# A change to a kernel

A Trainium2 kernel in raw Bass. Each change is traced through the code before it is run; then its result is given, and at the end why.

## The inputs

From the reference program:

~~~python
kernel_name = 'mk_sandwich_d1_jaxref_r2_dba93c'
_drawn_inputs = setup_inputs
def setup_inputs(seed: int=0):
    np.random.seed(seed)
    _w = jnp.asarray
    def _L0_attn_setup():
        import math
        import jax, jax.numpy as jnp
        import numpy as np
        B, S, D, H = (2, 1024, 512, 16)
        HD = D // H
        key = jax.random.key(seed)
        k1, k2, k3 = jax.random.split(key, 3)
        h = jax.random.normal(k1, (B, S, D), dtype=jnp.float32)
        Wqvk = jax.random.normal(k2, (D, 3 * D), dtype=jnp.float32) * (1.0 / math.sqrt(D))
        Wo = jax.random.normal(k3, (D, D), dtype=jnp.float32) * (1.0 / math.sqrt(D))
        return {'h': h, 'Wqvk': Wqvk, 'Wo': Wo}
    _L0_attn_in = _L0_attn_setup()
    def _L0_ffn_setup():
        import jax, jax.numpy as jnp
        import numpy as np
        B, S, D_MODEL, D_FF = (4, 1024, 512, 2048)
        def _quantum_transform(hidden, theta, w_real, w_imag):
            imag = w_imag * jnp.sin(theta + hidden * 0.1)
            quantum_phase = jnp.cos(theta) * w_real + jnp.sin(theta) * w_imag
            return hidden + quantum_phase * imag * 0.1
        key = jax.random.key(seed)
        ks = jax.random.split(key, 8)
        return {'x': jax.random.normal(ks[0], (B, S, D_MODEL), dtype=jnp.float32), 'W1': jax.random.normal(ks[1], (D_MODEL, D_FF), dtype=jnp.float32) * (1.0 / np.sqrt(D_MODEL)), 'b1': jnp.zeros((D_FF,), dtype=jnp.float32), 'quantum_phases': jax.random.normal(ks[2], (D_FF,), dtype=jnp.float32) * (2.0 * np.pi), 'quantum_weights_real': jax.random.normal(ks[3], (D_FF,), dtype=jnp.float32) * 0.1, 'quantum_weights_imag': jax.random.normal(ks[4], (D_FF,), dtype=jnp.float32) * 0.1, 'W2': jax.random.normal(ks[5], (D_FF, D_MODEL), dtype=jnp.float32) * (1.0 / np.sqrt(D_FF)), 'b2': jnp.zeros((D_MODEL,), dtype=jnp.float32)}
    _L0_ffn_in = _L0_ffn_setup()
    _d = {'L0_attn_h': _L0_attn_in['h'], 'L0_attn_Wqvk': _L0_attn_in['Wqvk'], 'L0_attn_Wo': _L0_attn_in['Wo'], 'L0_ffn_W1': _L0_ffn_in['W1'], 'L0_ffn_b1': _L0_ffn_in['b1'], 'L0_ffn_quantum_phases': _L0_ffn_in['quantum_phases'], 'L0_ffn_quantum_weights_real': _L0_ffn_in['quantum_weights_real'], 'L0_ffn_quantum_weights_imag': _L0_ffn_in['quantum_weights_imag'], 'L0_ffn_W2': _L0_ffn_in['W2'], 'L0_ffn_b2': _L0_ffn_in['b2']}
    _x0 = _d['L0_attn_h']
    _d['L0_attn_h'] = jax.random.normal(jax.random.fold_in(jax.random.key(seed), 1), (8, 1024, 512), dtype=_x0.dtype)
    del _x0
    return _d
def setup_inputs(seed=0):
    import zlib
    import numpy as np
    out = dict(_drawn_inputs(seed))
    spreads = {'L0_ffn_b1': (0.0, 0.1), 'L0_ffn_b2': (0.0, 0.1)}
    factors = {'L0_ffn_quantum_phases': 8.0,
     'L0_ffn_quantum_weights_real': 39.4,
     'L0_ffn_quantum_weights_imag': 8.0}
    for name, (base, spread) in spreads.items():
        noise = np.random.default_rng([zlib.crc32(name.encode()), seed]).standard_normal(out[name].shape)
        drawn = base * np.exp(spread * noise) if base else spread * noise
        out[name] = jnp.asarray(drawn.astype(out[name].dtype))
    for name, factor in factors.items():
        out[name] = (out[name] * factor).astype(out[name].dtype)
    return out
~~~

## The kernel

This version passes the check below. Parts that the changes do not touch are left out, as marked.

~~~python
import math
from contextlib import ExitStack
from dataclasses import dataclass
import concourse.bass as bass
from concourse import mybir
F32 = mybir.dt.float32
F32R = mybir.dt.float32r
BF16 = mybir.dt.bfloat16
F16 = mybir.dt.float16
I32 = mybir.dt.int32
ALU = mybir.AluOpType
ACT = mybir.ActivationFunctionType
AX_X = mybir.AxisListType.X
P = 128
BATCH, SEQ, D = 8, 1024, 512
# ... lines 16 to 37 left out
def power_of_two_steps(dve, then, amax, top, top_turned, row, top_row, top_spread, spread, pow2, scale):
# ... lines 39 to 43 left out
    then(dve.tensor_scalar(pow2.bitcast(I32), pow2.bitcast(I32), EXPONENT, None, ALU.bitwise_and))
# ... lines 45 to 64 left out
def identity_matrix(pool, tile, sem, before=0):
    pool.memset(tile, 0.0).then_inc(sem, 1)
    pool.wait_ge(sem, before + 1)
    pool.affine_select(out=tile, in_=tile, compare_op=ALU.not_equal, fill=1.0, base=0,
                       pattern=[[-1, P]], channel_multiplier=1).then_inc(sem, 1)
QT = SEQ // P
QC = 256
TQ = QC // P
NC = SEQ // QC
STEPS = [(c, j) for c in range(NC) for j in range(TQ * (c + 1))]
NS = len(STEPS)
SPLIT_OF = [sum(1 for cc, jj in STEPS[:k] if jj >= TQ * cc or jj % 2) for k in range(NS)]
SPLITS = SPLIT_OF[-1] + 1
LAST_OF_C = [max(k for k, (c, _j) in enumerate(STEPS) if c == cc) for cc in range(NC)]
UNITS = GROUPS
def score_pieces():
    out = []
    for i in range(QT):
        for half in range(i // TPC + 1):
            n = min((i + 1) * P - half * CH, CH)
            per = CH // n
            out += [(i, half, list(range(h, h + per)), n) for h in range(0, HPG, per)]
    return out
LAG = 6
TURN_AT = [k + LAG + 2 for k in LAST_OF_C]
PIECES = score_pieces()
PIECES_AT = dict(enumerate((3, 3, 3, 3, 2, 2, 1, 2, 2, 3, 2, 2, 3, 2, 2, 3)))
MAX_AT = 17
V_FREE_AT = LAG + 1
Q_FREE_AT = LAST_OF_C[CH // QC - 1] + 1
K_FREE_AT = max(k for k, (_c, j) in enumerate(STEPS) if j < TPC) + 1
# ... lines 96 to 104 stand in the diff
KQ = 3 * HD
KM = KQ + 2
MS = 2.0 ** 14
class Feed:
    def __init__(self, nc, ctx):
        def sb(name, shape, dt=F32):
            return ctx.enter_context(nc.sbuf_tensor("s_" + name, shape, dt))
        def sem(name):
            return ctx.enter_context(nc.semaphore("s_" + name))
        self.xin = sb("x", [P, 2, TPC, D])
        self.xh = sb("xh", [P, TPC, 2, D], F16)
        self.xT = sb("xT", [P, 2, KT, CH], F16)
        self.w1 = sb("w1", [P, 2, KT, FF // 4], F16)
        self.w2 = sb("w2", [P, 2, NF // 4, D], F16)
        self.b2s = sb("b2", [P, D])
        self.stats = sb("stats", [P, 2, TPC, 6])
        self.seen = sb("seen", [P, 1])
        self.mv = sb("mv", [P, 2, TPC, 2])
        self.ve = sb("ve", [P, 2, TPC])
        self.rstd = sb("rstd", [P, 2, TPC])
        self.half = sb("half", [P, TPC])
        self.eps = sb("eps", [P, 2, TPC])
        self.const, self.b2_loaded, self.w1_loaded, self.w2_loaded = (sem(n) for n in (
            "const", "b2_loaded", "w1_loaded", "w2_loaded"))
        self.x_loaded = [sem(f"x_loaded{e}") for e in range(2)]
        self.stats_done, self.mv_done, self.ve_done, self.rstd_done = (sem(n) for n in (
            "stats_done", "mv_done", "ve_done", "rstd_done"))
        self.normed, self.x_hi, self.x_lo, self.turning = (sem(n) for n in ("normed", "x_hi", "x_lo", "turning"))
        self.xT_loaded = [sem(f"xT_loaded{e}") for e in range(2)]
# ... lines 134 to 141 left out
def row_statistics(dve, feed, number, which, src):
    for t in range(TPC):
        last = dve.bn_stats(feed.stats[:, which, t, :], src[:, t, :])
    last.then_inc(feed.stats_done, 1)
    dve.wait_ge(feed.stats_done, number + 1)
    dve.tensor_copy(feed.seen[:, :], feed.stats[:, which, 0, 0:1])
    for t in range(TPC):
        last = dve.bn_aggr(feed.mv[:, which, t, :], feed.stats[:, which, t, :])
    last.then_inc(feed.mv_done, 1)
def scale_rows(dve, feed, number, which, dst, src, done):
    dve.wait_ge(feed.rstd_done, number + 1)
    for t in range(TPC):
        last = dve.tensor_scalar(dst[:, t, :], src[:, t, :], feed.mv[:, which, t, 0:1],
                                 feed.rstd[:, which, t:t + 1], ALU.subtract, ALU.mult)
    last.then_inc(done, 1)
def deviations(pool, feed, number, which):
    pool.wait_ge(feed.mv_done, number + 1)
    pool.tensor_tensor(feed.ve[:, which], feed.mv[:, which, :, 1], feed.eps[:, which, :], ALU.add
                       ).then_inc(feed.ve_done, 1)
    pool.wait_ge(feed.ve_done, number + 1)
    pool.tensor_tensor(feed.rstd[:, which], feed.ve[:, which], feed.half[:, :], ALU.pow).then_inc(feed.rstd_done, 1)
class Units:
    def __init__(self, nc, ctx):
        def sb(name, shape, dt=F32):
            return ctx.enter_context(nc.sbuf_tensor("u_" + name, shape, dt))
        def sem(name):
            return ctx.enter_context(nc.semaphore("u_" + name))
        self.qp = [sb(f"qp{b}", [KM, HPG, SEQ], F16) for b in range(2)]
        self.kp = [sb(f"kp{b}", [KM, HPG, SEQ], F16) for b in range(2)]
        self.vt = sb("vt", [P, 2, QT, HPG * VH], F16)
        self.xr = sb("xr", [P, 2, D])
        self.ident = sb("ident", [P, P])
        self.identb, self.mask_q, self.mask_k = (sb(n, [P, P], BF16) for n in ("identb", "mask_q", "mask_k"))
        self.mx = sb("mx", [P, HPG, QT])
        self.mx2 = sb("mx2", [P, HPG, QT - TPC, 2])
        self.nm = sb("nm", [HPG * QT, 2, P], F16)
        self.const = sem("const")
# ... lines 179 to 194 left out
def load_x(sp, units, x_v, i, t):
    sp.dma_start(units.xr[:, t % 2, :], x_v[i, t]).then_inc(units.xr_loaded[t % 2], 16)
# ... lines 197 to 211 left out
def turn_maxima(pe, units, out):
    return pe.transpose(out[0:HPG * QT, 0:P], units.mx[:, :, :].rearrange("p h i -> p (h i)"), units.ident[:, :])
def piece_maximum(dve, units, src, m, number):
# ... lines 215 to 219 left out
    if m == len(PIECES) - 1:
        dve.wait_ge(units.released, number)
        dve.tensor_reduce(units.mx[:, :, TPC:QT], units.mx2[:, :, :, :], AX_X, ALU.max).then_inc(units.max_ready, 1)
def negative_maxima(dve, units, src, v):
    dve.tensor_scalar(units.nm[:, 0, :], src[0:HPG * QT, 0:P], -1 / MS, None, ALU.mult).then_inc(units.nm_hi, 1)
    dve.wait_ge(units.nm_hi, v + 1)
    dve.scalar_tensor_tensor(units.nm[:, 1, :], src[0:HPG * QT, 0:P], -1 / MS, units.nm[:, 0, :], ALU.mult,
                             ALU.subtract).then_inc(units.released, 1)
def qkv_phase(nc, x, w_qvk, w_o, w1, w2, vectors, weights, units, qk_parts, v_parts):
# ... lines 229 to 231 left out
    STAGE = 4
# ... lines 233 to 248 left out
    with ctx:
        def sb(name, shape, dt=F32):
            return ctx.enter_context(nc.sbuf_tensor(name, shape, dt))
        def sem(name):
            return ctx.enter_context(nc.semaphore("q_" + name))
# ... lines 254 to 260 left out
        mv = sb("q_mv", [P, 2, TPC, 2])
        ve = sb("q_ve", [P, 2, TPC])
        rstd = sb("q_rstd", [P, 2, TPC])
        half = sb("q_half", [P, TPC])
        eps = sb("q_eps", [P, TPC])
# ... lines 266 to 273 left out
        stage = sb("q_stage", [P, STAGE, 2, CH], F16)
# ... lines 275 to 289 left out
        const, vec_step = sem("const"), sem("vec_step")
        top_turned, top_spread = sem("top_turned"), sem("top_spread")
        x_loaded = [sem(f"x_loaded{e}") for e in range(2)]
        stats_done, mv_done, normed = sem("stats_done"), sem("mv_done"), sem("normed")
# ... lines 294 to 297 left out
        stored = [sem(f"stored{n}") for n in range(STAGE)]
# ... lines 299 to 320 left out
        with nc.Block() as block:
            @block.sync
            def _(sp):
# ... lines 324 to 330 left out
                def turns(n, e, m):
                    if m == QK - 3:
                        turn(n + 1, 1 - e, 0)
                    elif m == QK - 2:
                        turn(n + 1, 1 - e, 1)
                    elif m == QK - 1:
                        turn(n + 1, 1 - e, 2)
                        turn(n + 1, 1 - e, 3)
                def store(i, e):
                    n = 2 * i + e
                    for m in range(QK):
                        sp.wait_ge(out_lo, MM * n + m + 1 + MM)
                        sp.dma_start(qk_parts[i, m].rearrange("l p t -> p l t")[:, :, e * CH:(e + 1) * CH],
                                     stage[:, m % STAGE]).then_inc(stored[m % STAGE], 16)
# ... lines 345 to 348 left out
                def load_piece(job):
                    if SLOTS <= job < PIECES_W + SLOTS:
                        sp.wait_ge(piece_max, job - SLOTS + 1)
                    elif job >= PIECES_W + SLOTS:
# ... lines 353 to 358 left out
                    elif piece <= KT:
# ... lines 360 to 377 left out
                def store_peeled(i, e):
                    n = 2 * i + e
                    for m in range(QK):
                        sp.wait_ge(out_lo, MM * n + m + 1 + MM)
                        sp.dma_start(qk_parts[i, m].rearrange("l p t -> p l t")[:, :, e * CH:(e + 1) * CH],
                                     stage[:, m % STAGE]).then_inc(stored[m % STAGE], 16)
# ... lines 384 to 398 left out
                def first_units(part):
                    if part == 0:
                        for s in stored:
# ... lines 402 to 406 left out
                    elif part == 2:
# ... lines 408 to 412 left out
                for s in (*stored, v_stored):
# ... lines 414 to 442 left out
                for s in stored:
# ... lines 444 to 447 left out
            def _(pool):
                def rstd_of(n, e):
                    pool.wait_ge(mv_done, n + 1)
                    pool.tensor_tensor(ve[:, e], mv[:, e, :, 1], eps[:, :], ALU.add).then_inc(ve_done, 1)
                    pool.wait_ge(ve_done, 2 * n + 1)
                    pool.tensor_tensor(ve[:, e], ve[:, e], half[:, :], ALU.pow).then_inc(ve_done, 1)
                    pool.wait_ge(ve_done, 2 * n + 2)
                    pool.tensor_tensor(rstd[:, e], ve[:, e], xs[:, :], ALU.mult).then_inc(rstd_done, 1)
                pool.memset(half[:, :], -0.5).then_inc(const, 1)
                pool.memset(xs[:, :], XS).then_inc(const, 1)
                pool.memset(eps[:, :], EPS).then_inc(const, 1)
                identity_matrix(pool, ident[:, :], const, 3)
                pool.memset(ones[:, :], 1.0).then_inc(const, 1)
                pool.memset(limits[:, :, :], 0.0)
                pool.memset(weights.wo_eps, EPS).then_inc(const, 1)
                pool.wait_ge(const, 7)
# ... lines 464 to 467 left out
                pool.memset(vstage[:, :, :, 0, HD:VF], 1.0).then_inc(const, 1)
                pool.memset(vstage[:, :, :, 1:VP, HD:VF], 0.0).then_inc(const, 1)
                pool.memset(units.identb[:, :], 0.0).then_inc(units.const, 1)
                pool.memset(units.mask_q[:, :], 0.0).then_inc(units.const, 1)
                pool.memset(units.mask_k[:, :], 0.0).then_inc(units.const, 1)
                pool.wait_ge(units.const, 3)
                pool.affine_select(out=units.identb[:, :], in_=units.identb[:, :], compare_op=ALU.not_equal, fill=1.0,
                                   base=0, pattern=[[-1, P]], channel_multiplier=1).then_inc(units.const, 1)
                pool.affine_select(out=units.mask_q[:, :], in_=units.mask_q[:, :], compare_op=ALU.is_ge, fill=MASKED,
                                   base=0, pattern=[[-1, P]], channel_multiplier=1).then_inc(units.const, 1)
                pool.affine_select(out=units.mask_k[:, :], in_=units.mask_k[:, :], compare_op=ALU.is_ge, fill=MASKED,
                                   base=0, pattern=[[1, P]], channel_multiplier=-1).then_inc(units.const, 1)
                for b in range(2):
                    pool.wait_ge(units.const, 6 + b)
                    pool.memset(units.kp[b][KQ:KM, :, :], MS).then_inc(units.const, 1)
                pool.wait_ge(units.const, 8)
# ... lines 484 to 488 left out
            def _(dve):
                steps = [0]
                def then(ins):
                    steps[0] += 1
                    ins.then_inc(vec_step, 1)
                    dve.wait_ge(vec_step, steps[0])
                def ln_stats(n, e, turn):
# ... lines 496 to 498 left out
                    last.then_inc(stats_done, 1)
                    dve.wait_ge(stats_done, n + 1)
                    dve.tensor_copy(seen[:, 0:1], stats[:, e, 0, 0:1])
                    for t in range(TPC):
                        last = dve.bn_aggr(mv[:, e, t, :], stats[:, e, t, :])
                    last.then_inc(mv_done, 1)
                def ln_apply(n, e):
                    dve.wait_ge(rstd_done, n + 1)
                    for t in range(TPC):
                        last = dve.tensor_scalar(xin[:, e, t, :], xin[:, e, t, :], mv[:, e, t, 0:1],
# ... lines 509 to 540 left out
                def first_maxima(items):
                    for at, (what, piece) in items:
# ... lines 543 to 549 left out
                def reduce_angles():
                    then(dve.tensor_scalar(turns, th, 1 / TWO_PI, ROUND, ALU.mult, ALU.add))
                    then(dve.tensor_scalar(turns, turns, -ROUND, None, ALU.add))
                    then(dve.scalar_tensor_tensor(thr, turns, -C1, th, ALU.mult, ALU.add))
                    then(dve.scalar_tensor_tensor(thr, turns, -C2, thr, ALU.mult, ALU.add))
                    then(dve.scalar_tensor_tensor(thr, turns, -C3, thr, ALU.mult, ALU.add))
                    then(dve.tensor_scalar(sin_a, thr, PI_IN, -PI_IN, ALU.min, ALU.max))
                    then(dve.tensor_scalar(cos_a, thr, math.pi / 2, None, ALU.add))
                    then(dve.tensor_scalar(over, cos_a, PI_IN, -TWO_PI, ALU.is_gt, ALU.mult))
                    then(dve.tensor_tensor(cos_a, cos_a, over, ALU.add))
                    then(dve.tensor_scalar(cos_a, cos_a, PI_IN, -PI_IN, ALU.min, ALU.max))
                def coefficients():
                    turn0, coef = weights.turn0, weights.coef
                    then(dve.scalar_tensor_tensor(turn0, bias, SLOPE, thr, ALU.mult, ALU.add))
# ... lines 564 to 567 left out
                    then(dve.tensor_tensor(cos_t, cos_t, sin_t, ALU.add))
# ... lines 569 to 576 left out
                def scales():
                    dve.wait_ge(tops_loaded, 16)
                    then(dve.tensor_reduce(pow2[:, :], all_tops[:, :, :].rearrange("p q w -> p w q"), AX_X, ALU.max))
                    then(dve.tensor_scalar(pow2[:, :].bitcast(I32), pow2[:, :].bitcast(I32), EXPONENT, None,
# ... lines 581 to 598 left out
                def centre(job):
                    rows = slot(job).rearrange("p (k d) -> p k d", k=KT)
                    dve.wait_ge(piece_loaded[job % SLOTS], 16 * (job // SLOTS + 1))
                    if job == 0:
                        dve.tensor_reduce(row_mean[:, :], rows, AX_X, ALU.add).then_inc(centred, 1)
# ... lines 604 to 659 left out
            def _(act):
# ... lines 661 to 665 left out
                def chunk(i, e, last):
                    n = 2 * i + e
                    for kind, m in SCHED:
# ... lines 669 to 673 left out
                        if m < QK:
                            act.wait_ge(stored[m % STAGE], 16 * (2 * n + m // STAGE) + START)
# ... lines 676 to 716 left out
            def _(pe):
# ... lines 718 to 742 left out
                def first_item(at, what, piece):
                    if at == 0:
                        pe.wait_ge(units.const, 8)
# ... lines 746 to 763 left out
                                first_item(at, what, piece)
                pe.wait_ge(vec_step, KT + 1)
                pe.wait_ge(const, 7)
                pe.transpose(pt[0:1, 0, 0:P], top[:, :], ident[:, :]).then_inc(top_turned, 1)
                pe.wait_ge(vec_step, KT + 2)
                pe.matmul(pt[:, 1, 0:2], ones[:, :], top_row[:, :].to_broadcast([1, 2]), start=True, stop=True
                          ).then_inc(top_spread, 1)
                pe.wait_ge(vec_loaded, 64)
                pe.transpose(pt[:, 0, P:P + 4 * NF], vec_rows[:, :], ident[0:4 * NF, 0:4 * NF]).then_inc(vec_turned, 1)
                pe.wait_ge(const, 9)
                first_outputs()
                chunk(0, 0, True)
                chunk(0, 1, False)
                for n in range(NCH - 2 * PEELED, NCH):
                    chunk(n // 2, n % 2, False)
class Stage:
    def __init__(self, before, this, after):
        self.before, self.this, self.after = before, this, after
        self.wo_at = (WO_AT if after else WO_AT_LAST, WO_AT if this else WO_AT_LAST)
        self.slots = [(u, k) for u in range(UNITS if this else 1) for k in range(NS if this else TAIL)]
        self.work = self.shared_work()
    def earlier(self, u, k, lag):
        s = u * NS + k - lag
        if s < 0:
            return (s // NS, s % NS) if self.before else None
        return (s // NS, s % NS) if self.this else None
    def tiles(self, u, k, lag):
        s = u * NS + k - lag
        for m, (this, before) in enumerate(zip(*self.wo_at)):
            if s == this + (UNITS - 1) * NS and self.this:
# ... lines 794 to 799 stand in the diff
            if self.this and (u < UNITS - 1 or self.after):
                n = sum(PIECES_AT.get(kk, 0) for kk in range(k))
                out += [(u, k, "piece", u + 1, m) for m in range(n, n + PIECES_AT.get(k, 0))]
                if k == MAX_AT:
                    out.append((u, k, "max", u + 1, 0))
            for c, at in enumerate(TURN_AT):
                e = self.earlier(u, k, at)
                if e and e[1] == 0:
                    out.append((u, k, "turn", e[0], c))
        return out
    def at(self, u, k):
        return [(n, what, unit, m) for n, (uu, kk, what, unit, m) in enumerate(self.work) if (uu, kk) == (u, k)]
FIRST, MIDDLE, LAST, DRAIN = Stage(False, True, True), Stage(True, True, True), Stage(True, True, False), \
    Stage(True, False, False)
def work_before(i, stage):
    if stage is FIRST:
        return len(AHEAD)
    n = len(AHEAD) + len(FIRST.work) - len(MIDDLE.work)
    if stage is DRAIN:
        n += len(LAST.work) - len(MIDDLE.work)
    return n + len(MIDDLE.work) * i
assert len(MIDDLE.work) % 2 == 0
def wait(engine, sem, count):
    if not (isinstance(count, int) and count <= 0):
        engine.wait_ge(sem, count)
def attention_phase(nc, x, weights, units, feed, qk_parts, v_parts, x1, b2):
    PR, HR, YR = 10, 10, TPC
# ... lines 827 to 833 stand in the diff
            return ctx.enter_context(nc.sbuf_tensor("a_" + name, shape, dt))
        def ps(name, shape):
            return ctx.enter_context(nc.psum_tensor("a_" + name, shape, F32))
        def sem(name):
            return ctx.enter_context(nc.semaphore("a_" + name))
        wo, exp_scale, eps = weights.wo, weights.exp_scale, weights.wo_eps
        qp, kp, vt, xr = units.qp, units.kp, units.vt, units.xr
        ident, identb, mask_k = units.ident, units.identb, units.mask_k
        prob = sb("prob", [P, PR, HPG, QC])
        prob_hi = sb("prob_hi", [P, HR, HPG, QC], F16)
        prob_lo = sb("prob_lo", [P, HR, HPG, QC], F16)
        lift = sb("lift", [P, 1])
        rden = sb("rden", [P, TQ, HPG])
        o = sb("o", [P, 2, TQ, P])
        oT = sb("oT", [P, 2, GROUPS + 1, SEQ], F16)
# ... lines 849 to 856 stand in the diff
        acc = ps("acc", [P, CH])
        pwo = ps("pwo", [P, D])
        const = sem("const")
        qk_loaded, v_loaded, xr_loaded = units.qk_loaded, units.v_loaded, units.xr_loaded
        work_done, released = units.work_done, units.released
        max_ready, nm_stored = units.max_ready, units.nm_stored
# ... lines 863 to 869 stand in the diff
        rows = prob[:, ROWS_IN % PR:ROWS_IN % PR + 2].rearrange("p s h q -> p (s h q)").rearrange(
            "p (t d) -> p t d", d=D)
        def projected(t, stage_of_tile):
            if stage_of_tile is DRAIN and t in OWN_BANK:
                bank = OWN_BANK[t]
                return pst[:, bank // 2, bank % 2 * 2:bank % 2 * 2 + 2, :].rearrange("p h q -> p (h q)")
            return pwo[:, :]
        def in_last(stage, u, k, slot):
            return (stage is LAST and (u, k) == (UNITS - 1, slot)) or (stage is DRAIN and k == slot - NS)
        with nc.Block() as block:
            def first_query(k):
                c, j = STEPS[k]
                return P * max(0, j - TQ * c)
            def halves_at(k):
                c, j = STEPS[k]
                if j >= TQ * c:
                    return 1
                return 2 * (j % 2)
            def turned_group(g, batch_parity):
                return GROUPS if g == 0 and batch_parity else g
            def run_all(engine, run):
                run(0, FIRST, 0)
                with engine.Fori(0, BATCH // 2 - 1) as pair:
                    run(2 * pair + 1, MIDDLE, 1)
                    run(2 * pair + 2, MIDDLE, 0)
                run(BATCH - 1, LAST, 1)
                run(BATCH, DRAIN, 0)
            @block.sync
            def _(sp):
                x1_v = x1.rearrange("b (t p) d -> b t p d", p=P)
                def run(i, stage, parity):
                    for u, k in stage.slots:
                        v = UNITS * i + u
                        if k == 0 and stage.this and (u < UNITS - 1 or stage.after) and not (stage is FIRST and u == 0):
                            sp.wait_ge(st_done, NS * v)
                            load_qk(sp, units, qk_parts, i, u + 1, 1, True)
                            load_qk(sp, units, qk_parts, i, u + 1, 1, False)
                        if k == V_FREE_AT and stage.this and (u < UNITS - 1 or stage.after) and \
                                not (stage is FIRST and u == 0):
                            sp.wait_ge(pv_done, NS * v)
                            load_v(sp, units, v_parts, i, u + 1)
                        if k == Q_FREE_AT and stage.this and (u < UNITS - 2 or stage.after):
                            sp.wait_ge(st_done, NS * v + Q_FREE_AT)
                            load_qk(sp, units, qk_parts, i, u + 2, 0, True)
# ... lines 914 to 920 stand in the diff
                                load_x(sp, units, x_v, i + b, t + 2)
                            elif stage is not DRAIN:
                                load_x(sp, units, x_v, i + b + 1, t + 2 - QT)
                        if in_last(stage, u, k, FEED_LOAD):
                            for s in y_stored:
                                sp.wait_ge(s, 16 * QT // YR)
                            load_rows(sp, feed, x1[2:BATCH + 2].rearrange("b (c t p) d -> (b c) p t d", p=P, t=TPC), 0, 0)
                            for n in range(KT):
                                sp.dma_start(feed.w1[:, :, n, :], weights.parts[n][:, :, 0:FF // 4]
                                             ).then_inc(feed.w1_loaded, 16)
                            sp.dma_start(feed.w2[:, :, :, :], weights.parts[KT].rearrange("p a (k d) -> p a k d", d=D)
                                         ).then_inc(feed.w2_loaded, 16)
                            sp.dma_start(feed.b2s[:, :], b2.rearrange("(o d) -> o d", o=1).broadcast_to([P, D])
                                         ).then_inc(feed.b2_loaded, 16)
                        if in_last(stage, u, k, FEED_HALVES):
                            for t in range(TPC):
                                turn_rows(sp, feed, feed.xT, 0, 0, t)
                        if k == MAX_AT:
                            for at, what, unit, _m in stage.at(u, k):
                                if what == "max":
                                    sp.wait_ge(released, work_before(i, stage) + at + 1)
                                    store_max(sp, units, unit % 2)
                run_all(sp, run)
            @block.tensor
            def _(pe):
                def shared(i, at, before, what, unit, m, stage):
                    bank = (work_before(0, stage) + at) % 2
                    wait(pe, released, before + at - 1)
                    if what == "piece":
# ... lines 950 to 953 left out
                    elif what == "max":
# ... lines 955 to 961 left out
                def project(i, before, b, t, g, stage, parity):
                    n = QT * (i + b) + t
                    if g == 0 and stage is DRAIN and t in OWN_BANK:
                        pe.wait_ge(exp_done, NS * UNITS * BATCH)
                    elif g == 0 and stage is DRAIN and t > max(OWN_BANK):
                        wait(pe, y_done, n + min(OWN_BANK) - t)
                    elif g == 0:
# ... lines 969 to 974 left out
                    for w, a in PASSES:
                        last = pe.matmul(projected(t, stage), oT[:, a, held, t * P:(t + 1) * P], wo[:, w, g, :],
# ... lines 977 to 980 left out
                def scores(i, u, k, heads):
                    c, j = STEPS[k]
                    b, slot, v, off = u % 2, k % 2, UNITS * i + u, first_query(k)
                    if heads[0] == 0:
                        if k == 0:
                            pe.wait_ge(nm_stored, 32 * v + 32)
                        wait(pe, exp_done, NS * v + k - 1)
# ... lines 988 to 1020 left out
                def run(i, stage, parity):
                    before = work_before(i, stage)
                    for u, k in stage.slots:
                        e = stage.earlier(u, k, LAG)
                        items = stage.at(u, k)
                        for part in range(PARTS):
                            if part < 2 and stage.this:
# ... lines 1028 to 1030 left out
                            for at, what, unit, m in (items[part:part + 1] if part < PARTS - 1 else items[part:]):
                                shared(i, at, before, what, unit, m, stage)
                        for part in range(2):
                            for b, t in stage.tiles(u, k, part):
# ... lines 1035 to 1038 left out
            def _(act):
                def exponentials(i, u, k):
                    v, off = UNITS * i + u, first_query(k)
                    wait(act, lo_done, SPLITS * (v + (k - PR) // NS) + SPLIT_OF[(k - PR) % NS] + 1)
                    act.wait_ge(st_done, NS * v + k + 1)
                    act.activation(prob[:, k % PR, :, off:QC], pst[:, k % 2, :, off:QC], ACT.Exp, scale=exp_scale,
                                   bias=lift[:, :]).then_inc(exp_done, 1)
                def high(i, u, k):
                    v, off, steps = UNITS * i + u, first_query(k), halves_at(k)
                    if not steps:
                        return
                    first = k - steps + 1
                    act.wait_ge(exp_done, NS * v + k + 1)
                    wait(act, pv_done, NS * v + k - HR + 1)
                    act.activation(prob_hi[:, first % HR:first % HR + steps, :, off:QC],
                                   prob[:, first % PR:first % PR + steps, :, off:QC], ACT.Copy).then_inc(hi_done, 1)
                def run(i, stage, parity):
                    for u, k in stage.slots:
                        if stage.this:
# ... lines 1058 to 1066 left out
                act.wait_ge(const, CONST)
                run_all(act, run)
            @block.vector
            def _(dve):
                def maxima(i, at, before, what, unit, m, bank):
                    dve.wait_ge(work_done, before + at + 1)
                    if what == "piece":
                        piece_maximum(dve, units, pw[:, bank], m, before + at + 1)
                    else:
                        v = UNITS * i + unit
                        wait(dve, nm_stored, 32 * v)
                        negative_maxima(dve, units, pw[:, bank], v)
                def normalise(i, u, c):
                    n = NC * (UNITS * i + u) + c
                    sums = acc[:, 0:TQ * HPG * VF].rearrange("p (t h f) -> p t h f", t=TQ, f=VF)
                    dve.wait_ge(pv_done, NS * (UNITS * i + u) + LAST_OF_C[c] + 1)
                    dve.reciprocal(rden[:, :, :], sums[:, :, :, HD]).then_inc(rden_done, 1)
                    dve.wait_ge(rden_done, n + 1)
                    dve.tensor_tensor(o[:, c % 2].rearrange("p t (h f) -> p t h f", f=HD), sums[:, :, :, 0:HD],
                                      rden[:, :, :].unsqueeze(3).to_broadcast([P, TQ, HPG, HD]), ALU.mult
                                      ).then_inc(o_done, 1)
                def turned(i, u, c, at, before, bank, parity):
                    cols, held = slice(c * QC, (c + 1) * QC), turned_group(u % UNITS, parity)
                    dve.wait_ge(work_done, before + at + 1)
                    dve.tensor_copy(oT[:, 0, held, cols], pw[:, bank, 0:QC]).then_inc(oT_hi, 1)
                    dve.wait_ge(oT_hi, NC * (UNITS * i + u) + c + 1)
                    dve.tensor_tensor(oT[:, 1, held, cols], pw[:, bank, 0:QC],
                                      oT[:, 0, held, cols], ALU.subtract).then_inc(released, 1)
                def wo_stats(i, t, stage):
                    s, n = t % YR, QT * i + t
                    dve.wait_ge(wo_done, n + 1)
                    dve.bn_stats(stats[:, s, :], projected(t, stage)).then_inc(stats_done, 1)
# ... lines 1099 to 1111 stand in the diff
                        turned(i, unit, m, at, before, bank, parity)
                    else:
                        maxima(i, at, before, what, unit, m, bank)
                def run(i, stage, parity):
                    before = work_before(i, stage)
# ... lines 1117 to 1129 stand in the diff
                        if in_last(stage, u, k, FEED_SCALE):
                            dve.wait_ge(lo_done, SPLITS * (UNITS * BATCH - 1) + SPLIT_OF[ROWS_IN + 1] + 1)
                            scale_rows(dve, feed, 0, 1, rows, feed.xin[:, 0], feed.normed)
                        if in_last(stage, u, k, FEED_HALVES):
                            for t in range(TPC):
                                dve.wait_ge(feed.x_hi, t + 1)
                                dve.scalar_tensor_tensor(feed.xh[:, t, 1, :], rows[:, t, :], XS, feed.xh[:, t, 0, :],
                                                         ALU.mult, ALU.subtract).then_inc(feed.x_lo, 1)
                run_all(dve, run)
            @block.gpsimd
            def _(pool):
                def low(i, u, k):
                    v, off, steps = UNITS * i + u, first_query(k), halves_at(k)
                    if not steps:
                        return
                    first = k - steps + 1
                    pool.wait_ge(hi_done, SPLITS * v + SPLIT_OF[k] + 1)
                    pool.tensor_tensor(prob_lo[:, first % HR:first % HR + steps, :, off:QC],
# ... lines 1148 to 1159 stand in the diff
                        if e:
# ... lines 1161 to 1174 stand in the diff
    ROUND = 1.5 * 2 ** 23
    HB = 4
    AR = 2
    LAG = 2
    QF = NF // 4
    READ_AT, POST_AT = 2, (3, 5)
    STATS_AT, APPLY_AT = 7, 9
    HALVES_AT = {10: 0, 11: 1, 12: 2, 13: 3}
    ctx = ExitStack()
    with ctx:
        def sb(name, shape, dt=F32):
            return ctx.enter_context(nc.sbuf_tensor("f_" + name, shape, dt))
        def sem(name):
            return ctx.enter_context(nc.semaphore("f_" + name))
        w1s = sb("w1", [P, 2, KT, FF - QF * P], F16)
        w2s = sb("w2", [P, 2, NF - QF, D], F16)
        xh, xin, b2s = feed.xh, feed.xin, feed.b2s
        xT = [feed.xT, sb("xT", [P, 2, KT, CH], F16)]
        work = sb("work", [P, TPC, D])
        act_r = sb("act", [P, AR, 2, CH], F16)
        hidden_work = sb("hidden_work", [P, 4, CH])
        arg = hidden_work[:, 0:2]
        whole = hidden_work[:, 2:4]
        vec, coef, turn0, fold = weights.vec, weights.coef, weights.turn0, weights.fold
        stats, seen, mv, ve, rstd, half, eps = (feed.stats, feed.seen, feed.mv, feed.ve, feed.rstd, feed.half,
                                                feed.eps)
        ph = ctx.enter_context(nc.psum_tensor("f_ph", [P, HB, CH], F32))
        py = ctx.enter_context(nc.psum_tensor("f_py", [P, TPC, D], F32))
        w1_loaded = [feed.w1_loaded] + [sem(f"w1_loaded{n}") for n in range(1, 4)]
# ... lines 1204 to 1206 left out
        stats_done, mv_done, ve_done, rstd_done = feed.stats_done, feed.mv_done, feed.ve_done, feed.rstd_done
# ... lines 1208 to 1224 left out
        with nc.Block() as block:
            @block.sync
            def _(sp):
# ... lines 1228 to 1247 left out
                for s in feed.x1_stored:
                    sp.wait_ge(s, 16 * BATCH * QT // TPC)
# ... lines 1250 to 1265 left out
            def _(pool):
# ... lines 1267 to 1273 left out
                for t in range(TPC):
                    number = 2 * NCH - 1 + t
                    pool.wait_ge(mv_done, number + 1)
                    pool.tensor_tensor(ve[:, 0, t:t + 1], mv[:, 0, t, 1:2], eps[:, 0, t:t + 1], ALU.add
                                       ).then_inc(ve_done, 1)
                    pool.wait_ge(ve_done, number + 1)
                    pool.tensor_tensor(rstd[:, 0, t:t + 1], ve[:, 0, t:t + 1], half[:, t:t + 1], ALU.pow
                                       ).then_inc(rstd_done, 1)
            @block.vector
            def _(dve):
# ... lines 1284 to 1291 left out
                def post_read(n):
                    for t in range(TPC):
                        dve.wait_ge(w2_done, TPC * n + t + 1 + START)
                        dve.tensor_tensor(work[:, t, :], py[:, t, :], b2s[:, :], ALU.add).then_inc(y_read, 1)
# ... lines 1296 to 1298 left out
                def post_residual(n, e, number):
                    scale(number, 0, work, work, y_normed)
                    dve.wait_ge(y_normed, n + 1)
                    dve.tensor_tensor(work[:, :, :], work[:, :, :], xin[:, e], ALU.add).then_inc(y_final, 1)
                def last_rows(n, e):
                    number = 2 * n + 1
                    for t in range(TPC):
                        dve.wait_ge(w2_done, TPC * n + t + 1 + START)
                        dve.tensor_tensor(work[:, t, :], py[:, t, :], b2s[:, :], ALU.add).then_inc(y_read, 1)
                        dve.wait_ge(y_read, TPC * n + t + 1 + START)
                        dve.bn_stats(stats[:, 0, t, :], work[:, t, :]).then_inc(stats_done, 1)
                        dve.wait_ge(stats_done, number + t + 1)
                        dve.tensor_copy(seen[:, :], stats[:, 0, t, 0:1])
                        dve.bn_aggr(mv[:, 0, t, :], stats[:, 0, t, :]).then_inc(mv_done, 1)
# ... lines 1313 to 1315 left out
                def last_row(n, e, t):
                    dve.wait_ge(rstd_done, 2 * n + t + 2)
                    dve.tensor_scalar(work[:, t, :], work[:, t, :], mv[:, 0, t, 0:1], rstd[:, 0, t:t + 1],
                                      ALU.subtract, ALU.mult).then_inc(y_normed, 1)
                    dve.wait_ge(y_normed, n + t + 1)
                    dve.tensor_tensor(work[:, t, :], work[:, t, :], xin[:, e, t, :], ALU.add).then_inc(y_final, 1)
# ... lines 1322 to 1325 left out
                def chunk(i, e, first, last):
                    n = 2 * i + e
                    number = 2 * n
                    for f in range(NF):
# ... lines 1330 to 1334 left out
                        dve.tensor_scalar(whole[:, s, :], arg[:, s, :], ROUND, -ROUND, ALU.add, ALU.add
# ... lines 1336 to 1342 left out
                        dve.scalar_tensor_tensor(whole[:, s, :], arg[:, s, :], coef[:, f:f + 1], ph[:, f % HB, :],
                                                 ALU.mult, ALU.add).then_inc(q_done, 1)
# ... lines 1345 to 1357 left out
                steps = [0]
                def then(ins):
                    steps[0] += 1
                    ins.then_inc(vec_step, 1)
                    dve.wait_ge(vec_step, steps[0])
                for s in (q_done, y_read, act_lo):
                    dve.sem_inc(s, START)
                dve.wait_ge(feed.const, 2)
                then(dve.tensor_scalar(eps[:, 0, :], eps[:, 0, :], fold[:, 3:4], None, ALU.mult))
# ... lines 1367 to 1379 left out
            def _(act):
# ... lines 1381 to 1385 left out
                def activate(n, f, F, s, r):
# ... lines 1387 to 1391 left out
                    elif f == 0:
# ... lines 1393 to 1397 left out
                def chunk(i, e, first, last):
                    n = 2 * i + e
                    for f in range(NF):
# ... lines 1401 to 1409 left out
                        elif not first:
# ... lines 1411 to 1424 left out
            def _(pe):
# ... lines 1426 to 1457 left out
                def chunk(i, e, first, last):
                    n = 2 * i + e
                    for f in range(NF):
# ... lines 1461 to 1465 left out
                        elif not first:
# ... lines 1467 to 1484 left out
        def sb(name, shape, dt=F32):
            return ctx.enter_context(nc.sbuf_tensor("w_" + name, shape, dt))
# ... lines 1487 to 1515 left out
~~~

## The check

Each version is built for the chip and then run in the instruction-level simulator with its race detector on. The run must end, and the outputs must be finite and agree with the reference within bounds. A version can fail by a data race, a semaphore race, a deadlock, NaN or inf, wrong values, a read of memory that it has not written, or a refusal by the build. The simulator fills memory that was never written with NaN and refuses most reads of bytes that still belong to an earlier tile.

## Change 1, to the kernel above

~~~diff
--- before.py
+++ after.py
@@ -96,9 +96,13 @@
 WO_AT = list(range(10, 10 + 8 * QT, 8))
 WO_AT_LAST = [10, 15, 20, 21, 25, 26, 28, 29]
 OWN_BANK = {3: 0, 4: 1, 5: 2, 6: 3}
-WO_STATS, WO_SMALL, WO_OUT, WO_STORE = 2, 2, 4, 5
+WO_STATS, WO_OUT, WO_STORE = 2, 6, 7
+LAST_OUT, LAST_STORE = 3, 4
+ROOT_STEPS = 8
+ROOT_AT = {(2, 1): (0,), (3, 0): (1,), (3, 1): (2,), (4, 0): (3,), (4, 1): (4,), (5, 0): (5,), (5, 1): (6,), (6, 0): (7,)}
+ROOT_BITS, ROOT_NEAR, ROOT_GAIN = 0x5F1FFFF9, 2.38924456, 0.703952253
 assert all(TURN_AT[t // TQ] < at < 2 * NS + TURN_AT[t // TQ] for t, at in enumerate(WO_AT))
-TAIL = WO_AT_LAST[-1] + WO_STORE + 1 - NS
+TAIL = WO_AT_LAST[-1] + LAST_STORE + 1 - NS
 assert sum(PIECES_AT.values()) == len(PIECES)
 FIRST_OF_SECOND = next(m for m, (i, _half, _heads, _n) in enumerate(PIECES) if i >= TPC)
 AHEAD = [("piece", m) for m in range(len(PIECES))] + [("max", 0)]
@@ -794,6 +798,8 @@
                 yield 0, m
             if s == before - NS and self.before:
                 yield -1, m
+    def last_batch(self, b):
+        return (b == 0 and self.this and not self.after) or not self.this
     def shared_work(self):
         out = []
         for u, k in self.slots:
@@ -827,7 +833,7 @@
     FEED_LOAD, FEED_STATS, FEED_SCALE, FEED_HALVES = 2, 14, 18, 22
     ROWS_IN = 10
     LIFT = 8 * math.log(2)
-    CONST = 2
+    CONST = 1
     ctx = ExitStack()
     with ctx:
         def sb(name, shape, dt=F32):
@@ -849,8 +855,7 @@
         stats = sb("stats", [P, YR, 6])
         seen = sb("seen", [P, 1])
         mv = sb("mv", [P, YR, 2])
-        small = sb("small", [P, YR, 2])
-        half = sb("half", [P, 1])
+        root = sb("root", [P, ROOT_STEPS])
         y = feed.xin[:, 1]
         pw = ps("pw", [P, 2, CH])
         pst = ps("pst", [P, 2, HPG, QC])
@@ -863,7 +868,7 @@
         st_done, exp_done, hi_done = sem("st_done"), sem("exp_done"), sem("hi_done")
         lo_done, pv_done = sem("lo_done"), sem("pv_done")
         rden_done, o_done, oT_hi = sem("rden_done"), sem("o_done"), sem("oT_hi")
-        stats_done, mv_done, small_done = sem("stats_done"), sem("mv_done"), sem("small_done")
+        stats_done, mv_done, root_step = sem("stats_done"), sem("mv_done"), sem("root_step")
         wo_done, y_done = sem("wo_done"), sem("y_done")
         y_stored = feed.x1_stored
         x_v = x.rearrange("b (t p) d -> b t p d", p=P)
@@ -914,7 +919,9 @@
                         if k == K_FREE_AT and stage.this and (u < UNITS - 2 or stage.after):
                             sp.wait_ge(st_done, NS * v + K_FREE_AT)
                             load_qk(sp, units, qk_parts, i, u + 2, 0, False)
-                        for b, t in stage.tiles(u, k, WO_STORE):
+                        stored = [(b, t) for b, t in stage.tiles(u, k, WO_STORE) if not stage.last_batch(b)]
+                        stored += [(b, t) for b, t in stage.tiles(u, k, LAST_STORE) if stage.last_batch(b)]
+                        for b, t in stored:
                             sp.wait_ge(y_done, QT * (i + b) + t + 1)
                             sp.dma_start(x1_v[i + b + 2, t], y[:, t % YR, :]).then_inc(y_stored[t % YR], 16)
                             if t + 2 < QT:
@@ -1099,13 +1106,45 @@
                     dve.wait_ge(stats_done, n + 1)
                     dve.tensor_copy(seen[:, :], stats[:, s, 0:1])
                     dve.bn_aggr(mv[:, s, :], stats[:, s, :]).then_inc(mv_done, 1)
+                def wo_root(i, t, step):
+                    n = QT * i + t
+                    v, y0, h0, y1, h1, slope, bow, y = (root[:, c:c + 1] for c in range(ROOT_STEPS))
+                    g2 = ROOT_GAIN * ROOT_GAIN
+                    if step == 0:
+                        dve.wait_ge(mv_done, n + 1)
+                        dve.tensor_tensor(v, mv[:, t % YR, 1:2], eps, ALU.add).then_inc(root_step, 1)
+                        return
+                    dve.wait_ge(root_step, ROOT_STEPS * n + step)
+                    if step == 1:
+                        dve.tensor_scalar(y0.bitcast(I32), v.bitcast(I32), -0.5, float(ROOT_BITS), ALU.mult, ALU.add
+                                          ).then_inc(root_step, 1)
+                    elif step == 2:
+                        dve.scalar_tensor_tensor(h0, y0, v, y0, ALU.mult, ALU.mult).then_inc(root_step, 1)
+                    elif step == 3:
+                        dve.scalar_tensor_tensor(y1, h0, -ROOT_NEAR, y0, ALU.add, ALU.mult).then_inc(root_step, 1)
+                    elif step == 4:
+                        dve.scalar_tensor_tensor(h1, y1, v, y1, ALU.mult, ALU.mult).then_inc(root_step, 1)
+                    elif step == 5:
+                        dve.tensor_scalar(slope, h1, -ROOT_GAIN * g2 * g2 * 3 / 8, ROOT_GAIN * g2 * 10 / 8, ALU.mult,
+                                          ALU.add).then_inc(root_step, 1)
+                    elif step == 6:
+                        dve.tensor_tensor(bow, slope, h1, ALU.mult).then_inc(root_step, 1)
+                    else:
+                        dve.scalar_tensor_tensor(y, bow, -ROOT_GAIN * 15 / 8, y1, ALU.add, ALU.mult
+                                                 ).then_inc(root_step, 1)
                 def wo_out(i, t, stage):
                     s, n = t % YR, QT * i + t
-                    dve.wait_ge(small_done, 2 * n + 2)
+                    dve.wait_ge(root_step, ROOT_STEPS * (n + 1))
                     dve.wait_ge(xr_loaded[t % 2], 16 * (QT // 2 * i + t // 2 + 1))
                     wait(dve, y_stored[s], 16 * (QT // YR * i + t // YR))
-                    dve.scalar_tensor_tensor(y[:, s, :], projected(t, stage), small[:, s, 1:2], xr[:, t % 2, :], ALU.mult,
+                    dve.scalar_tensor_tensor(y[:, s, :], projected(t, stage), root[:, ROOT_STEPS - 1:ROOT_STEPS], xr[:, t % 2, :], ALU.mult,
                                              ALU.add).then_inc(y_done, 1)
+                def roots(i, stage, u, k, late):
+                    for (lag, end), steps in ROOT_AT.items():
+                        for b, t in stage.tiles(u, k, lag):
+                            if end == late and not stage.last_batch(b):
+                                for step in steps:
+                                    wo_root(i + b, t, step)
                 def shared(i, at, before, what, unit, m, stage, parity):
                     bank = (work_before(0, stage) + at) % 2
                     if what == "turn":
@@ -1117,13 +1156,22 @@
                     for u, k in stage.slots:
                         for b, t in stage.tiles(u, k, WO_STATS):
                             wo_stats(i + b, t, stage)
+                            if stage.last_batch(b):
+                                for step in range(ROOT_STEPS):
+                                    wo_root(i + b, t, step)
+                        roots(i, stage, u, k, 0)
                         for at, what, unit, m in stage.at(u, k):
                             shared(i, at, before, what, unit, m, stage, parity)
                         e = stage.earlier(u, k, LAG)
                         if e and e[1] in LAST_OF_C:
                             normalise(i, e[0], STEPS[e[1]][0])
+                        roots(i, stage, u, k, 1)
                         for b, t in stage.tiles(u, k, WO_OUT):
-                            wo_out(i + b, t, stage)
+                            if not stage.last_batch(b):
+                                wo_out(i + b, t, stage)
+                        for b, t in stage.tiles(u, k, LAST_OUT):
+                            if stage.last_batch(b):
+                                wo_out(i + b, t, stage)
                         if in_last(stage, u, k, FEED_STATS):
                             dve.wait_ge(feed.x_loaded[0], 16)
                             row_statistics(dve, feed, 0, 1, feed.xin[:, 0])
@@ -1148,12 +1196,6 @@
                                        prob[:, first % PR:first % PR + steps, :, off:QC],
                                        prob_hi[:, first % HR:first % HR + steps, :, off:QC], ALU.subtract
                                        ).then_inc(lo_done, 1)
-                def wo_small(i, t):
-                    n, s = QT * i + t, t % YR
-                    pool.wait_ge(mv_done, n + 1)
-                    pool.tensor_tensor(small[:, s, 0:1], mv[:, s, 1:2], eps, ALU.add).then_inc(small_done, 1)
-                    pool.wait_ge(small_done, 2 * n + 1)
-                    pool.tensor_tensor(small[:, s, 1:2], small[:, s, 0:1], half[:, :], ALU.pow).then_inc(small_done, 1)
                 def run(i, stage, parity):
                     for u, k in stage.slots:
                         e = stage.earlier(u, k, 1)
@@ -1161,14 +1203,10 @@
                             low(i, *e)
                         if in_last(stage, u, k, FEED_STATS + 1):
                             deviations(pool, feed, 0, 1)
-                        for b, t in stage.tiles(u, k, WO_SMALL):
-                            wo_small(i + b, t)
                 pool.memset(feed.half[:, :], -0.5).then_inc(feed.const, 1)
                 pool.memset(feed.eps[:, :, :], EPS).then_inc(feed.const, 1)
                 pool.wait_ge(feed.const, 2)
-                pool.memset(half[:, :], -0.5).then_inc(const, 1)
                 pool.memset(lift[:, :], LIFT).then_inc(const, 1)
-                pool.wait_ge(const, 2)
                 run_all(pool, run)
 def ffn_phase(nc, x1, weights, feed, out):
     TURN = 6.283185
~~~

### Trace

1. The hunks, in order.
 - Constants: `WO_OUT` 4 to 6 and `WO_STORE` 5 to 7. `LAST_OUT, LAST_STORE = 3, 4`, `ROOT_STEPS`, `ROOT_AT` and the root constants are new. `TAIL` now uses `LAST_STORE`.
 - `Stage.last_batch` is new.
 - `CONST` 2 to 1.
 - Buffers: `small` and `half` go; `root` `[P, 8]` arrives, one copy.
 - Semaphores: `small_done` becomes `root_step`.
 - SP: stores use two lags.
 - DVE: `wo_root`, `roots`, new `wo_out` operands and a new order in `run`.
 - Pool: `wo_small`, its call and the `half` memset go.

2. Constants by hand. `QT`=8, `NC`=4, `TQ`=2, so `NS`=2+4+6+8=20 and `LAST_OF_C`=[1,5,11,19]. `WO_AT`=10,18,...,66. `TAIL`=29+4+1-20=14, so DRAIN runs k=0..13. The last store is at 29+4=33, which is DRAIN k=13, the last slot. `FEED_HALVES`=22 falls on k=2. The range covers everything.

3. `last_batch`. For LAST, b=0 gives true and b=-1 gives false. DRAIN gives true. FIRST and MIDDLE give false. Batch 7's tiles run in LAST and DRAIN on `WO_AT_LAST`, the others on `WO_AT`. The `stored` list keeps tile order, because batch 6's tiles in LAST end at slot 66-20+7=53, before batch 7's first at 60+10. This closes.

4. `CONST`. Only the `lift` memset still increments `const`, once, and ACT waits `CONST`=1 before using `lift`. Pool no longer reads `half`. The feed memsets keep their own `feed.const`. This closes.

5. Arithmetic of `wo_root`. Are the constants and signs right? Step 3 gives y1=(h0-2.389)·y0, so the usual estimate is -G·y1. Step 4's h1=y1²v, and G²h1 is the true h. Steps 5 and 6 give bow=(10/8·G³)h1-(3/8·G⁵)h1². Step 7 gives y1·(bow-15G/8) = -G·y1·(15/8-10h/8+3h²/8), which is the third-order correction. Step 1 does integer bits in the fp32 ALU; the Trainium skill's VectorE page says integers are exact only below 2^24, so the start value loses its low bits, which two refinements absorb. The operands are SBUF `[P,1]` columns. This closes. The local `y` shadows the outer buffer only inside `wo_root`.

6. Root steps on ordinary batches. Tile at slot a: stats and `mv` at a+2, step 0 late in a+2, step 7 early in a+6 (`(6, 0): (7,)`), and `wo_out` at a+6 after that. The next tile begins at a+8, step 0 at a+10. So one copy of `root` suffices there. Counts: step s, from 1 to 7, waits `8n+s`, which is exactly the increments before it; `wo_out` waits `8(n+1)`, which is step 7's own increment. Each read has its producer's wait. The 8-slot spacing also suits `pwo`: in slot order `wo_out` at a+6 precedes the next tile at a+8, whose first matmul waits for `y_done`.

7. Does the batch change mix counts? Batch 6's last tile ends at LAST slot 46+6=52, and batch 7's first starts at 60+12=72. The n order is kept, so `root_step` stays monotone.

8. Root steps on the last batch. All eight steps run in `WO_STATS`, lag 2, and the read is at `LAST_OUT`, lag 3. `WO_AT_LAST = [10, 15, 20, 21, 25, 26, 28, 29]`. Tile 0: roots at 12, read at 13. Tile 1: 17 and 18. Tile 2 at 20: roots at 22, read at 23. Tile 3 at 21: roots at 23. Tiles 2 and 3 meet in slot 23, DRAIN k=3. Which goes first there?

9. DVE `run` at DRAIN k=3. `stage.tiles(0, 3, 2)` has s=1 and `before - NS`=21-20=1, so it yields (-1, 3). The code runs `wo_stats` and then `for step in range(ROOT_STEPS)` for tile 3, with `.then_inc(root_step, 1)` on each. Step 7 writes column 7 of the only `root`. Later in the same slot `stage.tiles(0, 3, LAST_OUT)` has s=0=20-20, so `wo_out` runs for tile 2 and reads `root[:, ROOT_STEPS - 1:ROOT_STEPS]`. Its own value from slot 22 has been overwritten.

10. Is tile 3's step 7 ordered before that read? With n the number of tile 2, step 7 of tile 3 raises `root_step` to 8(n+2). `wo_out` waits only `ROOT_STEPS * (n + 1)` = 8(n+1), met since slot 22. Could something between them cover it? `roots` skips last-batch tiles. `stage.at` at k=3 is empty, since the only drain turn is at TURN_AT 27, k=7. `normalise` needs slot 17 in `LAST_OF_C`, and it is not. The remaining waits are `xr_loaded[0]` and `y_stored[2]`, both DMA counts raised by loads and stores for earlier tiles. Nothing waits for 8(n+2). So a column written by one DVE instruction is read by the next with no wait. The Trainium skill's VectorE page states that the DRAIN does not make a same-engine read-after-write safe: a `[P,1]` statistic used as the next op's scalar operand is read stale. This is that case, on the scalar operand of `scalar_tensor_tensor`.

11. The same collision recurs: tiles 4 and 5 (25, 26) in slot 28, tiles 6 and 7 (28, 29) in slot 31. Even if the order held, tile 2 would be scaled by tile 3's reciprocal root, a wrong factor for its rows.

12. Deadlock around this? PE's tile 3 is in `OWN_BANK` and waits `exp_done`, not tile 2's `y_done`, so tile 3's `wo_done` arrives. Tile 7 waits for `y_done` of n+3-7, which is tile 2's completion, reachable at slot 23. No cycle appears. Some PE project lines are left out.

13. Weighing. Steps 2 to 7 close. The fault is in the batch that drains: a shared `root` column is rewritten by the next tile and read with no covering wait. It is certain on every schedule, since the DVE queue order is fixed. The unordered write and read meets the race detector during the run, before any output comparison; wrong values stand behind it. The forecast is a data race on `root` column 7.

Verdict before the run: it fails with a data race (chance of passing: 4 in 100).

### Result

The version failed with a data race.

~~~text
RaceCondition: Single-core race (core 0)
READ(a_root) without proper synchronization with prior op WRITE(a_root) which is DVE instruction #3096, but this READ is only synchronized with DVE instructions through #3095.
Prior Instruction I-25609 : DVE TensorScalarPtr wait:S[a_root_step]>=479 out=[dt.float32@a_root_set+7:[[8, 128], [1, 1]]] in=[dt.float32@a_root_set+6:[[8, 128], [1, 1]], -1.3199104743749999, dt.float32@a_root_set+3:[[8, 128], [1, 1]]] op0=AluOpType.add reverse0=False op1=AluOpType.mult reverse1=False apply_transpose=False is_tensor_scalar_addr=False is_scalar_tensor_tensor=True is_tensor_tensor_scan=False negate_second_output=False  update:S[a_root_step]++1
Current Instruction I-25613 : DVE TensorScalarPtr wait:S[s_x1_stored2]>=224 out=[dt.float32@s_x_set+3072:[[4096, 128], [1, 512]]] in=[dt.float32@a_pwo_set:[[512, 128], [1, 512]], dt.float32@a_root_set+7:[[8, 128], [1, 1]], dt.float32@u_xr_set:[[1024, 128], [1, 512]]] op0=AluOpType.mult reverse0=False op1=AluOpType.add reverse1=False apply_transpose=False is_tensor_scalar_addr=False is_scalar_tensor_tensor=True is_tensor_tensor_scan=False negate_second_output=False  update:S[a_y_done]++1
~~~

## Trying a fix

Steps 9 to 11 found it: #3096, waiting for 479 = 8·59+7, is step 7 of batch 7's tile 3; the unordered read is tile 2's `wo_out`. Running `LAST_OUT` before `WO_STATS` reads each root before its column is rewritten, and needs no second copy.

~~~diff
--- before.py
+++ after.py
@@ -1155,4 +1155,7 @@
                     before = work_before(i, stage)
                     for u, k in stage.slots:
+                        for b, t in stage.tiles(u, k, LAST_OUT):
+                            if stage.last_batch(b):
+                                wo_out(i + b, t, stage)
                         for b, t in stage.tiles(u, k, WO_STATS):
                             wo_stats(i + b, t, stage)
@@ -1169,7 +1172,4 @@
                         for b, t in stage.tiles(u, k, WO_OUT):
                             if not stage.last_batch(b):
-                                wo_out(i + b, t, stage)
-                        for b, t in stage.tiles(u, k, LAST_OUT):
-                            if stage.last_batch(b):
                                 wo_out(i + b, t, stage)
                         if in_last(stage, u, k, FEED_STATS):
~~~

In slots 23, 28 and 31 tiles 2, 4 and 6 are now read before tiles 3, 5 and 7 start their roots, so `8(n+1)` covers the last write of column 7. Earlier `wo_out` could close a cycle, but its row load and store wait only for tiles written in earlier slots. No count or buffer changes. What remains is a fault hidden in the drain's left-out lines or in the accuracy of the root; both look unlikely. Chance of passing: 88 in 100.

The patched version passed the check.

The pass confirms that reading tiles 2, 4 and 6 ahead of the next tile's roots removes the race in the simulator; the patched version was not run on a chip. It cures the fault with no new wait or buffer. Given up: in the last batch, the next tile's statistics and roots in slots 23, 28 and 31, and the turn in tile 0's slot 13, now queue behind `wo_out`'s waits. A row of `root` per tile would also mend it.

## Why change 1 failed

The rule is the Trainium skill's, on its VectorE page: queue order does not make a DVE write safe for the next DVE read. A wait or an explicit drain must cover the last write of what is read, and `ROOT_STEPS * (n + 1)` covers only the tile's own. Before the change, `small[:, s, 1:2]` gave neighbouring tiles separate slots.

A chip may be harmed too: in queue order tile 2 gets tile 3's factor; a stale read would return its own by luck. Neither outcome was tried on a chip.

The trace in hindsight. The trace's forecast was right, and steps 9 and 10 decided it; the message names exactly their pair.

One slip, in step 10: `xr_loaded` is said to be raised by "loads and stores for earlier tiles", but the awaited 16·(4·7+2) = 480 includes tile 2's own row load.

Step 10 also cites stale reading without noting that the stale value here would be tile 2's own. Step 12 rested partly on left-out lines, and step 5's claim that two refinements absorb the lost bits was unproved. The patched version keeps the root arithmetic, so its pass settles step 5 for the simulator within the check's bounds. For step 12, the failing run shows that tile 3's `wo_done` arrived before tile 2's `wo_out`. The patched version's pass shows only that its own order has no deadlock. In all three slots of steps 8 and 11 the read now comes before the overwrite.

To carry over. When a per-tile slotted buffer is replaced by a single one, check every schedule, the tail's tighter spacing included, for a next tile's write landing before the previous tile's read, and whether the reader's wait covers that write.
